# A change to a kernel

A Trainium2 kernel in raw Bass. Each change is traced through the code before it is run; then its result is given, and at the end why.

## The inputs

From the reference program:

~~~python
kernel_name = 'mk_adj_preln_d2_adj_r2_4ad4a1'
~~~

The reference program's inputs, by name, type and shape:

~~~text
x: float32 [16, 512, 384]
adj: float32 [16, 512, 512]
L0_gnn_Wl: float32 [2, 384, 384]
L0_gnn_bl: float32 [2, 384]
L0_gnn_Ws: float32 [2, 384, 384]
L0_gnn_bs: float32 [2, 384]
L0_gnn_Wr: float32 [2, 384, 384]
L0_gnn_br: float32 [2, 384]
L0_gnn_ln_w: float32 [2, 384]
L0_gnn_ln_b: float32 [2, 384]
L1_gnn_W_left: float32 [2, 384, 384]
L1_gnn_W_right: float32 [2, 384, 384]
L1_gnn_W_lin: float32 [2, 384, 384]
L1_gnn_b_lin: float32 [2, 384]
L1_gnn_ln_a: float32 [2, 384]
L1_gnn_ln_b: float32 [2, 384]
~~~

## The kernel

This version passes the check below. Parts that the changes do not touch are left out, as marked.

~~~python
from contextlib import ExitStack
import concourse.bass as bass
from concourse import mybir
ALU = mybir.AluOpType
ACT = mybir.ActivationFunctionType
AX_X = mybir.AxisListType.X
F32 = mybir.dt.float32
F32R = mybir.dt.float32r
P = 128
LAYERS = 4
SOFT, EXPL, BOTH = (0, 1), (2, 3), (0, 1, 2, 3)
PLAIN, MAXED = (0,), (1,)
NORM_EPS, ATT_EPS, SOFT_EPS, EXP_EPS = 1e-5, 1e-10, 1e-12, 1e-3
# ... lines 14 to 19 left out
        nxt, none_next = (l + 1) % LAYERS, last and l == LAYERS - 1
# ... lines 21 to 36 left out
    it, earlier = it if isinstance(it, tuple) else (it, 0)
    return (it, earlier + int(turns))
class Signal:
    def __init__(self, ctx, nc, name, keys, step=1, ahead=0, lead=0):
        self.sem = ctx.enter_context(nc.semaphore(name))
        self.index = {k: n for n, k in enumerate(keys)}
        assert len(self.index) == len(keys)
        self.turn, self.step, self.ahead, self.lead = len(keys), step, ahead, lead
# ... lines 45 to 47 left out
    def at(self, it, key, back=0):
        it, earlier = it if isinstance(it, tuple) else (it, 0)
        return (it + 1) * (self.turn * self.step) + (self.index[key] + 1 - back + (self.lead - earlier) * self.turn) * self.step
def program(nc, x, adj, adj_t, wl, bl, ws, bs, wr, br, ln_w, ln_b, w_left, w_right, w_lin, b_lin, ln_a, ln_b2, norm_t, out):
    G, S, D = x.shape
    NT, NC, PAIRS = S // P, D // P, G // 2
    DX = D + 2
    SCALE = float(D) ** -0.5
# ... lines 56 to 59 left out
    def keys(section, layers, n, loop=LOOP):
        return [(b, l, i) for s, b, l in loop if s == section and l in layers for i in range(n)]
    def jobs_of(s, b, l):
        soft = l in SOFT
# ... lines 64 to 96 left out
        held, before = {}, {}
# ... lines 98 to 102 left out
    ROW_KEYS = [(b, l, t) for s, b, l in LOOP if l in SOFT and s in "EF" for t in ([0] if s == "E" else range(1, NT))]
    MAX_KEYS = [(b, l, t) for b, l, t in ROW_KEYS if l in MAXED]
    V_KEYS = [(b, l, i) for k, b, l, i in jobs if k == "V"]
    with ExitStack() as ctx:
        def sb(name, shape, dt=F32):
            return ctx.enter_context(nc.sbuf_tensor(name, shape, dt))
        def signal(name, k, step=1, ahead=0, lead=0):
            return Signal(ctx, nc, name, k, step, ahead, lead)
        bank = [ctx.enter_context(nc.psum_tensor(f"bank{i}", [P, 512], F32)) for i in range(8)]
        xin = [sb(f"xin{b}", [P, NT, D]) for b in range(2)]
        xs = [sb(f"x{b}", [P, NT, D]) for b in range(2)]
        adjs = [sb(f"adj{b}", [P, NT, S]) for b in range(2)]
        adjt = [sb(f"adjT{b}", [P, NT, S]) for b in range(2)]
# ... lines 116 to 119 left out
        htf = sb("hTf", [P, HRING, S])
        e = sb("e", [P, NT, S])
        upper = sb("upper", [P, NT, P])
        lower = sb("lower", [P, NT, P])
        athi = sb("attThi", [P, NT + 1, S], F32R)
        atlo = sb("attTlo", [P, NT + 1, S], F32R)
        vhi = sb("vhi", [P, 2 * NT, DX], F32R)
        vlo = sb("vlo", [P, 2 * NT, DX], F32R)
        mhi = vhi[:, :, :].rearrange("p a b -> p (a b)")[:, 0:2 * NC * S].rearrange("p (m s) -> p m s", s=S)
        mlo = vlo[:, :, :].rearrange("p a b -> p (a b)")[:, 0:2 * NC * S].rearrange("p (m s) -> p m s", s=S)
# ... lines 130 to 137 stand in the diff
        bias = sb("bias", [P, 3, D])
        gb = sb("gb", [P, 2, D])
        gbt = sb("gbT", [P, 2, 2, NC])
        ident = sb("ident", [P, P])
        m_up = sb("m_up", [P, P])
        m_lo = sb("m_lo", [P, P])
        half = sb("half", [P, 2, NT])
        stats = sb("stats", [P, NT, 6])
        xstats = sb("xstats", [P, NT, 6])
        carrier = sb("carrier", [P, 1])
# ... lines 148 to 154 stand in the diff
        adj_in = [signal(f"adj_in{b}", ["a"], 16, 1) for b in range(2)]
        adjt_in = [signal(f"adjT_in{b}", ["a"], 16, 1) for b in range(2)]
        w_in = [signal(f"w_in{s}", [1, 2, 3, 0], 16, 1) for s in range(3)]
        bias_in = [signal(f"bias_in{s}", [1, 2, 3, 0] if s == 2 else [1, 0], 16, 1) for s in range(3)]
# ... lines 159 to 161 left out
        full = {k: signal("full_" + k, ROW_KEYS if k == "U" else [(b, l, i) for kk, b, l, i in jobs if kk == k], 1,
                          {"T": NC, "U": 1}.get(k, 0))
                for k in ("T", "U", "M", "V", "HS", "D", "C", "UA", "UB")}
# ... lines 165 to 168 left out
        relu_done = signal("relu_done", keys("T", BOTH, NC), 1, NC)
        hthi_done = signal("hThi_done", keys("T", BOTH, NC), 1, NC)
        htlo_done = signal("hTlo_done", keys("T", BOTH, NC), 1, NC)
        max_done = signal("max_done", MAX_KEYS)
        nmax_done = signal("nmax_done", MAX_KEYS)
        above_done = signal("above_done", keys("E", SOFT, 2), 1, 2)
        exp_done = signal("exp_done", keys("F", BOTH, NT))
        masked_done = signal("masked_done", keys("F", SOFT, NT))
        diag_done = signal("diag_done", keys("F", SOFT, NT))
# ... lines 178 to 188 stand in the diff
        dhi_done = signal("dhi_done", keys("D", SOFT, NT + 1))
        dlo_done = signal("dlo_done", keys("D", SOFT, NT + 1))
        mhi_done = signal("mhi_done", keys("E", EXPL, 2 * NC), lead=1)
        mlo_done = signal("mlo_done", keys("E", EXPL, 2 * NC))
        adjr_done = signal("adjR_done", keys("E", (2,), 1))
        adjl_done = signal("adjL_done", keys("E", EXPL, 1))
        adjl2_done = signal("adjL2_done", keys("E", EXPL, 1))
        right_done = signal("right_done", keys("F", EXPL, NT))
        left_done = signal("left_done", keys("F", EXPL, NT))
        scores_done = signal("scores_done", keys("F", EXPL, NT))
        weighted_done = signal("weighted_done", keys("F", EXPL, NT))
# ... lines 200 to 215 stand in the diff
        affine_done = signal("affine_done", keys("R", BOTH, NT), lead=3)
        resid_done = signal("resid_done", keys("R", BOTH, NT))
        x_keys = [(b, 0 if s == "X" else 1, t) for s, b, l in LOOP if s in "XN" for t in range(NT)]
# ... lines 219 to 222 left out
        xva_done = signal("xva_done", x_one, 1, 2)
        xroot_done = signal("xroot_done", x_one, 1, 2)
        xoff_done = signal("xoff_done", x_one, 1, 2)
# ... lines 226 to 232 stand in the diff
        def e_turn(it, b, l):
            return ago(it, (b, l) == (0, 0))
        def turns(eng, run, own, split_w=None):
            for s in own:
                s.credit(eng)
            for s in AHEAD:
                run(*s, -1, None)
            if split_w:
                for s in range(3):
                    split_w(s, 0, -1)
            for s in LOOP:
                run(*s, 0, False)
            with eng.Fori(1, PAIRS - 1) as it:
                for s in LOOP:
                    run(*s, it, False)
            for s in LAST:
                run(*s, PAIRS - 1, True)
# ... lines 250 to 263 left out
        def _(sp):
# ... lines 265 to 270 left out
            def load_x(b, pair, h):
                rows = x[pair * 2 + b].rearrange("(t p) d -> p t d", p=P)
# ... lines 273 to 291 left out
            def run(s, b, l, it, last):
                nxt = (l + 1) % LAYERS
                if s == "F" and b == 0 and l in (0, 2):
                    prev = ago(it, l == 0)
                    sp.wait_ge(affine_done.sem, affine_done.at(prev, (1, 3 if l == 0 else 1, NT - 1)))
                    g_, b_ = (ln_w, ln_b) if l == 0 else (ln_a, ln_b2)
                    sp.dma_start(gb[:, 0, :], g_[1:2, :].partition_broadcast(P)).then_inc(gb_in.sem, 16)
                    sp.dma_start(gb[:, 1, :], b_[1:2, :].partition_broadcast(P)).then_inc(gb_in.sem, 16)
                if s == "F" and b == 0:
                    for w in range(3):
# ... lines 302 to 314 stand in the diff
                        sp.wait_ge(resid_done.sem, resid_done.at(it, (b, l, tiles.stop - 1)))
                        load_x(b, it + 1, h)
                if s == "R" and l == LAYERS - 1:
                    rows = out[it * 2 + b].rearrange("(t p) d -> p t d", p=P)
                    for h, tiles in enumerate(HALVES):
                        sp.wait_ge(resid_done.sem, resid_done.at(it, (b, l, tiles.stop - 1)))
                        sp.dma_start(rows[:, tiles, :], xs[b][:, tiles, :]).then_inc(stored[b].sem, 16)
# ... lines 322 to 326 left out
            with sp.Fori(1, PAIRS - 1) as it:
                for s in LOOP:
                    run(*s, it, False)
            for s in LAST:
                run(*s, PAIRS - 1, True)
            for b in range(2):
                sp.wait_ge(stored[b].sem, stored[b].at(PAIRS - 1, "o"))
        @block.tensor
        def _(pe):
            before = {False: occupants(LOOP), True: occupants(LAST)}
            def open_bank(job, it, last):
                if last is not None:
# ... lines 339 to 345 stand in the diff
            def split_product(dst, terms, ready=None):
                total = 3 * len(terms)
                k = 0
                for n, (shi, slo, rhi, rlo) in enumerate(terms):
                    if ready:
                        ready(n)
                    for a, c in ((shi, rhi), (shi, rlo), (slo, rhi)):
                        ins = pe.matmul(dst, a, c, start=(k == 0), stop=(k == total - 1))
                        k += 1
                return ins
            def wait_h(b, l, it):
                pe.wait_ge(hthi_done.sem, hthi_done.at(it, (b, l, NC - 1)))
# ... lines 358 to 361 left out
            def rows_times_w(job, b, t, s, it, last):
                dst = open_bank(job, it, last)
                cols = slice(t * P, (t + 1) * P)
                split_product(dst[:, 0:D], [(hthi[b][:, c, cols], htlo[b][:, c, cols], whi[:, s, c, :], wlo[:, s, c, :])
                                            for c in range(NC)]).then_inc(full[job[0]].sem, 1)
            def complete_scores(b, l, it):
                pe.wait_ge(above_done.sem, above_done.at(e_turn(it, b, l), (b, l, 1)))
                for t in range(1, NT):
                    dst = bank[bank_of[("U", b, l, t)]]
                    for j in range(min(t, NT - 2)):
                        ins = pe.transpose(dst[:, j * P:(j + 1) * P], (upper, lower)[j][:, t - 1 - j, :], ident[:, :])
                    ins.then_inc(full["U"].sem, 1)
            def run(s, b, l, it, last):
                soft = l in SOFT
                for job in jobs_of(s, b, l):
# ... lines 377 to 385 left out
                        ins.then_inc(full["T"].sem, 1)
# ... lines 387 to 395 left out
                            ins.then_inc(full["U"].sem, 1)
# ... lines 397 to 407 left out
                                                  for c in range(NC)]).then_inc(full["M"].sem, 1)
# ... lines 409 to 419 left out
                    if kind in ("UA", "UB"):
# ... lines 421 to 423 left out
                        cols = slice(i * P, (i + 1) * P)
                        dst = open_bank(job, it, last)
# ... lines 426 to 428 left out
                    if kind == "D":
# ... lines 430 to 434 left out
                        dst = open_bank(job, it, last)
                        for t in range(NT):
                            src = lower[:, t, :] if i == DIAG else upper[:, t, :] if t == i else e[:, t, i * P:(i + 1) * P]
                            ins = pe.transpose(dst[:, t * P:(t + 1) * P], src, ident[:, :])
                        ins.then_inc(full["D"].sem, 1)
                    if kind == "C" and soft:
                        cols = slice(i * P, (i + 1) * P)
                        dst = open_bank(job, it, last)
                        pairs = [(j, j) for j in range(i, NT)] + [(DIAG, NT + i)] + [(j, NT + j) for j in range(i)]
                        def parts_ready(k):
                            a = pairs[k][0]
                            pe.wait_ge(dhi_done.sem, dhi_done.at(it, (b, l, a)))
                            pe.wait_ge(dlo_done.sem, dlo_done.at(it, (b, l, a)))
# ... lines 448 to 457 stand in the diff
                        dst = open_bank(job, it, last)
                        def rows_ready(j):
                            pe.wait_ge(ahi_done.sem, ahi_done.at(it, (b, l, j)))
                            pe.wait_ge(alo_done.sem, alo_done.at(it, (b, l, j)))
                            pe.wait_ge(vhi_done.sem, vhi_done.at(it, (b, l, j)))
                            pe.wait_ge(vlo_done.sem, vlo_done.at(it, (b, l, j)))
                        split_product(dst[:, 0:DX], [(athi[:, j, cols], atlo[:, j, cols], linhi[:, j, :], linlo[:, j, :])
                                                     for j in range(NT)], rows_ready if i == 0 else None).then_inc(full["C"].sem, 1)
            pe.wait_ge(masks_done, 3)
            pe.wait_ge(const_done, 3)
            turns(pe, run, [*full.values(), row1_done])
        def source_of(kind, b, l, i):
            return bank[bank_of[(kind, b, l, i)]]
        @block.scalar
        def _(act):
            def split_w(s, l, it):
                act.wait_ge(w_in[s].sem, w_in[s].at(it, l))
# ... lines 475 to 482 stand in the diff
                    if last is not None and b == 1:
                        act.wait_ge(relu_done.sem, relu_done.at(ago(it, 1), (0, 0, NC - 1)))
                    if last is not None:
                        act.wait_ge(gain_done.sem, gain_done.at(ago(it, b), (b, LAYERS - 1, NT - 1)))
                src = xin[b] if ph == 0 else xs[b]
                for t in range(NT):
                    act.activation(n[:, t, :], src[:, t, :], ACT.Identity, bias=xvec["off"][:, b, ph, t:t + 1],
                                   scale=xvec["root"][:, b, ph, t:t + 1]).then_inc(xnorm_done.sem, 1)
            def normalise(b, l, it):
                act.wait_ge(off_done.sem, off_done.at(it, (b, l, 0)))
                for t in range(NT):
                    act.activation(n[:, t, :], n[:, t, :], ACT.Identity, bias=vecs["off"][:, b, l, t:t + 1],
                                   scale=vecs["rs"][:, b, l, t:t + 1]).then_inc(norm_done.sem, 1)
            def softmax_exp(b, l, t, it):
                act.wait_ge(nmax_done.sem, nmax_done.at(e_turn(it, b, l) if t == 0 else it, (b, l, t)))
                act.activation(e[:, t, :], source_of("U", b, l, t)[:, :], ACT.Exp, bias=vecs["nmax"][:, b, l, t:t + 1],
                               scale=SCALE, accum_out=vecs["esum"][:, b, l, t:t + 1]).then_inc(exp_done.sem, 1)
            def plain_exp(b, l, t, it):
                act.wait_ge(full["U"].sem, full["U"].at(e_turn(it, b, l) if t == 0 else it, (b, l, t)))
                act.activation(e[:, t, :], source_of("U", b, l, t)[:, :], ACT.Exp, scale=SCALE,
                               accum_out=vecs["esum"][:, b, l, t:t + 1]).then_inc(exp_done.sem, 1)
# ... lines 504 to 514 left out
            def run(s, b, l, it, last):
# ... lines 516 to 523 left out
                        act.wait_ge(full["T"].sem, full["T"].at(it, (b, l, c)))
# ... lines 525 to 531 left out
                            act.activation(htf[:, relu_done.index[(b, l, c)] % HRING, :], source_of("T", b, l, c)[:, :], ACT.Relu).then_inc(relu_done.sem, 1)
                if s == "E" and not soft:
                    for i in range(2 * NC):
                        act.wait_ge(full["M"].sem, full["M"].at(it, (b, l, i)))
                        act.activation(mhi[:, i, :], source_of("M", b, l, i)[:, :], ACT.Copy).then_inc(mhi_done.sem, 1)
# ... lines 537 to 540 left out
                    act.wait_ge(full["U"].sem, full["U"].at(it, (b, l, 0)))
# ... lines 542 to 570 left out
                if s == "D" and l in MAXED:
                    for i in range(NT + 1):
                        act.wait_ge(full["D"].sem, full["D"].at(it, (b, l, i)))
                        act.activation(athi[:, i, :], source_of("D", b, l, i)[:, :], ACT.Copy).then_inc(dhi_done.sem, 1)
                if s == "K":
                    if b == 1:
                        k, i = ("HS", NT - 1) if soft else ("V", NT - 1)
# ... lines 578 to 605 stand in the diff
            def weigh(b, l, t, it):
                dve.wait_ge(exp_done.sem, exp_done.at(it, (b, l, t)))
                dve.tensor_tensor(e[:, t, :], e[:, t, :], adjt[b][:, t, :], ALU.mult).then_inc(weighted_done.sem, 1)
# ... lines 609 to 621 left out
                dve.tensor_scalar(xvec["va"][:, b, ph, :], xmv[:, b, ph, :, 1], NORM_EPS, None, ALU.add).then_inc(xva_done.sem, 1)
            def row_max(b, l, t, it):
                dve.wait_ge(full["U"].sem, full["U"].at(it, (b, l, t)))
                dve.tensor_reduce(vecs["rmax"][:, b, l, t:t + 1], source_of("U", b, l, t)[:, :], AX_X, ALU.max).then_inc(max_done.sem, 1)
                dve.wait_ge(max_done.sem, max_done.at(it, (b, l, t)))
                dve.tensor_scalar(vecs["nmax"][:, b, l, t:t + 1], vecs["rmax"][:, b, l, t:t + 1], -SCALE, None,
                                  ALU.mult).then_inc(nmax_done.sem, 1)
# ... lines 629 to 633 left out
                                         vecs["diag"][:, b, l, t:t + 1]).then_inc(diag_done.sem, 1)
# ... lines 635 to 641 left out
                dve.scalar_tensor_tensor(out=xvec["off"][:, b, ph, :], in0=xmv[:, b, ph, :, 0], scalar=-1.0,
                                         in1=xvec["root"][:, b, ph, :], op0=ALU.mult, op1=ALU.mult).then_inc(xoff_done.sem, 1)
# ... lines 644 to 654 left out
            def run(s, b, l, it, last):
# ... lines 656 to 673 left out
                        dve.tensor_tensor(mlo[:, i, :], source_of("M", b, l, i)[:, :], mhi[:, i, :].bitcast(F32),
                                          ALU.subtract).then_inc(mlo_done.sem, 1)
# ... lines 676 to 681 left out
                if s == "F" and soft:
                    if l in PLAIN:
# ... lines 684 to 689 left out
                    if (b, l) == (0, 0) and not in_first(it):
                        offset_x(1, 0, x_turn(it, 1, 0))
# ... lines 692 to 708 stand in the diff
                            for tile in {NT: (0, 1), NT + 1: (2, 3)}.get(i, ()):
                                stats_x(*beside, tile, x_turn(it, *beside))
                            if i == NT + 2:
                                aggregate_x(*beside, x_turn(it, *beside))
                        if l in PLAIN and 1 <= i <= NT:
                            diagonal_parts(b, l, i - 1, it)
                        if l in PLAIN and i > NT:
                            plain_att_lo(b, l, i - NT - 1, it)
                        if l in MAXED and i >= NT:
                            diagonal_parts(b, l, i - NT, it)
# ... lines 719 to 725 stand in the diff
                    for t in range(NT):
                        lo = t * P
                        dve.wait_ge(full["UA"].sem, full["UA"].at(it, (b, l, t)))
                        if t == 0:
                            dve.wait_ge(ahi_done.sem, ahi_done.at(it, (b, l, 0), 1))
                        ua, ub = (source_of(k, b, l, t) for k in ("UA", "UB"))
                        if t == 0:
                            dve.tensor_tensor(e[:, t, 0:P], ua[:, P:2 * P], adjs[b][:, t, 0:P], ALU.mult)
                            dve.tensor_tensor(lower[:, t, :], ua[:, 0:P], upper[:, t, :], ALU.mult).then_inc(left_done.sem, 1)
                            dve.wait_ge(full["UB"].sem, full["UB"].at(it, (b, l, t)))
                            dve.tensor_tensor(e[:, t, P:S], ub[:, 0:S - P], adjs[b][:, t, P:S], ALU.mult).then_inc(right_done.sem, 1)
                        elif t < NT - 1:
# ... lines 738 to 740 left out
                            off = group_width("UB", t) - (S - lo)
# ... lines 742 to 758 left out
                if s == "H" and l in PLAIN:
                    plain_att_lo(b, l, NT - 1, it)
                    plain_att_lo(b, l, DIAG, it)
                if s == "H" and soft:
                    dve.wait_ge(bias_in[2].sem, bias_in[2].at(w_turn(it, l), l))
# ... lines 764 to 785 stand in the diff
                        dve.tensor_tensor(atlo[:, i, :], source_of("D", b, l, i)[:, :], athi[:, i, :].bitcast(F32),
                                          ALU.subtract).then_inc(dlo_done.sem, 1)
                if s == "K":
                    if soft:
# ... lines 790 to 810 stand in the diff
                    dve.wait_ge(stats_done.sem, stats_done.at(it, (b, l, NT - 1)))
                    dve.tensor_copy(carrier[:, :], stats[:, NT - 1, 0:1])
                    for t in range(NT):
# ... lines 814 to 839 stand in the diff
                    if b == 1 and none_left(l, last):
                        aggregate_x(1, 0, it)
                if s == "R" and last and (b, l) == (1, LAYERS - 1):
# ... lines 843 to 848 left out
            dve.memset(half[:, 0, :], 0.5).then_inc(const_done, 1)
            dve.memset(half[:, 1, :], -0.5).then_inc(const_done, 1)
# ... lines 851 to 858 stand in the diff
        def _(pool):
# ... lines 860 to 870 stand in the diff
                                   ALU.pow).then_inc(xroot_done.sem, 1)
            def affine(b, l, it):
                pool.wait_ge(gb_in.sem, gb_in.at(it, l))
                for t in range(NT):
                    pool.wait_ge(gain_done.sem, gain_done.at(it, (b, l, t)))
                    pool.tensor_tensor(hs[:, t, :], hs[:, t, :], gb[:, 1, :], ALU.add).then_inc(affine_done.sem, 1)
# ... lines 877 to 879 left out
            def run(s, b, l, it, last):
                soft = l in SOFT
# ... lines 882 to 885 left out
                if s == "T":
                    for c in range(NC):
                        pool.wait_ge(hthi_done.sem, hthi_done.at(it, (b, l, c)))
                        pool.tensor_tensor(htlo[b][:, c, :], htf[:, relu_done.index[(b, l, c)] % HRING, :], hthi[b][:, c, :].bitcast(F32),
                                           ALU.subtract).then_inc(htlo_done.sem, 1)
                if s == "F" and soft:
# ... lines 892 to 898 stand in the diff
                            pool.wait_ge(lower_done.sem, lower_done.at(it, (b, l, t)))
                            pool.tensor_tensor(blk, blk, m_lo[:, :], ALU.mult).then_inc(upper_done.sem, 1)
                        if l in MAXED and i < NT:
                            pool.wait_ge(masked_done.sem, masked_done.at(it, (b, l, i)))
                            pool.tensor_tensor(upper[:, i, :], diagonal(e)[i], m_up[:, :], ALU.mult).then_inc(upper_done.sem, 1)
                if s == "E" and not soft:
                    if l == 2:
                        pool.wait_ge(masked_done.sem, masked_done.at(it, (b, 1, NT - 1)))
                        for blk in diagonal(adjs[b]):
                            ins = pool.tensor_tensor(blk, blk, m_up[:, :], ALU.mult)
                        ins.then_inc(adjr_done.sem, 1)
# ... lines 910 to 912 left out
                        pool.wait_ge(full["D"].sem, full["D"].at(it, (1, 1, NT)))
                    for t, blk in enumerate(diagonal(adjt[b])):
                        ins = pool.tensor_tensor(upper[:, t, :], blk, m_up[:, :], ALU.mult)
                    ins.then_inc(adjl_done.sem, 1)
                    pool.wait_ge(adjl_done.sem, adjl_done.at(it, (b, l, 0)))
                    for t, blk in enumerate(diagonal(adjt[b])):
                        ins = pool.tensor_tensor(upper[:, t, :], blk, upper[:, t, :], ALU.subtract)
                    ins.then_inc(adjl2_done.sem, 1)
                if s == "F" and not soft:
                    for t in range(NT):
                        if t == 2 and beside:
                            root_x(*beside, it)
# ... lines 925 to 942 stand in the diff
                    if b == 1:
                        split_w(2, (l + 1) % LAYERS, it)
                if s == "R" and last and (b, l) == (1, LAYERS - 1):
# ... lines 946 to 951 left out
            for m, op, sign in ((ident, ALU.is_equal, 1), (m_up, ALU.is_gt, 1), (m_lo, ALU.is_gt, -1)):
                pool.affine_select(out=m[:, :], in_=m[:, :], compare_op=op, fill=0.0, base=0,
# ... lines 954 to 960 stand in the diff
def kernel(**inputs):
    import numpy as _np
    import concourse.bacc as _bacc
# ... lines 964 to 985 left out
~~~

## The check

Each version is built for the chip and then run in the instruction-level simulator with its race detector on. The run must end, and the outputs must be finite and agree with the reference within bounds. A version can fail by a data race, a semaphore race, a deadlock, NaN or inf, wrong values, a read of memory that it has not written, or a refusal by the build. The simulator fills memory that was never written with NaN and refuses most reads of bytes that still belong to an earlier tile.

## Change 1, to the kernel above

~~~diff
--- before.py
+++ after.py
@@ -130,8 +130,7 @@
         linhi = sb("linhi", [P, NT, DX], F32R)
         linlo = sb("linlo", [P, NT, DX], F32R)
         hs = sb("hs", [P, NT, D])
-        RING = 4
-        biased = sb("biased", [P, RING, D])
+        sums = sb("sums", [P, NT, 2])
         whi = sb("whi", [P, 3, NC, D], F32R)
         wlo = sb("wlo", [P, 3, NC, D], F32R)
         wraw = sb("wraw", [P, 3, NC, D])
@@ -148,7 +147,7 @@
         diag_scratch = sb("diag_scratch", [P, P])
         mv = sb("mv", [P, 2, LAYERS, NT, 2])
         vecs = {k: sb(k, [P, 2, LAYERS, NT]) for k in
-                ("rmax", "nmax", "esum", "dsum", "diag", "den", "rec", "rec2", "va", "vb", "root", "rs", "off")}
+                ("rmax", "nmax", "esum", "diag", "den", "rec", "va", "vb", "root", "rs", "off")}
         xmv = sb("xmv", [P, 2, 2, NT, 2])
         xvec = {k: sb("x" + k, [P, 2, 2, NT]) for k in ("va", "root", "off")}
         x_in = [[signal(f"x_in{b}_{h}", ["x"], 16, 1) for h in range(2)] for b in range(2)]
@@ -178,11 +177,12 @@
         upper_done = signal("upper_done", keys("F", SOFT, NT))
         lower_done = signal("lower_done", keys("F", SOFT, NT))
         den_done = signal("den_done", keys("H", SOFT, 1))
-        rec_done = signal("rec_done", keys("H", MAXED, 1))
-        rec2_done = signal("rec2_done", keys("H", MAXED, 1))
         ones_done = signal("ones_done", [0])
-        row_den_done = signal("row_den_done", keys("K", PLAIN, NT))
-        biased_done = signal("biased_done", V_KEYS)
+        row_den_done = signal("row_den_done", keys("K", SOFT, NT))
+        left_den_done = signal("left_den_done", keys("K", SOFT, NT))
+        sums_done = signal("sums_done", keys("K", BOTH, NT))
+        left_bias_done = signal("left_bias_done", keys("K", SOFT, NT), lead=6)
+        right_bias_done = signal("right_bias_done", keys("K", SOFT, NT), lead=6)
         vhi_done = signal("vhi_done", V_KEYS)
         vlo_done = signal("vlo_done", V_KEYS)
         hs_done = signal("hs_done", keys("H", SOFT, NT))
@@ -200,16 +200,14 @@
         ahi_done = signal("ahi_done", keys("F", EXPL, NT), lead=2)
         alo_done = signal("alo_done", keys("F", EXPL, NT))
         rsum_done = signal("rsum_done", keys("K", EXPL, NT), lead=5)
-        rrec_done = signal("rrec_done", keys("K", EXPL, NT), lead=5)
-        ctx_done = signal("ctx_done", keys("K", SOFT, NT))
-        ectx_done = signal("ectx_done", keys("K", EXPL, NT), lead=4)
+        ctx_done = signal("ctx_done", keys("K", BOTH, NT), lead=4)
         stats_done = signal("stats_done", keys("K", BOTH, NT))
         aggr_done = signal("aggr_done", keys("K", BOTH, NT))
         va_done = signal("va_done", keys("K", BOTH, 1))
         vb_done = signal("vb_done", keys("K", SOFT, 1))
         root_done = signal("root_done", keys("K", BOTH, 1))
         eps_done = signal("eps_done", keys("K", EXPL, 1))
-        rs_done = signal("rs_done", keys("K", (1, 2, 3), 1))
+        rs_done = signal("rs_done", keys("K", EXPL, 1))
         off_done = signal("off_done", keys("K", BOTH, 1))
         norm_done = signal("norm_done", keys("K", BOTH, NT))
         gain_done = signal("gain_done", keys("R", BOTH, NT))
@@ -226,7 +224,7 @@
         xnorm_done = signal("xnorm_done", [(b, ph, t) for b, ph in z_one for t in range(NT)], 1, NT)
         whi_done = [signal(f"whi_done{s}", [1, 2, 3, 0], 1, 1) for s in range(3)]
         wlo_done = [signal(f"wlo_done{s}", [1, 2, 3, 0], 1, 1) for s in range(3)]
-        empties = {"T": relu_done, "U": exp_done, "M": mlo_done, "V": biased_done, "HS": hs_done,
+        empties = {"T": relu_done, "U": exp_done, "M": mlo_done, "V": vlo_done, "HS": hs_done,
                    "D": dlo_done, "UA": left_done, "UB": right_done}
         def w_turn(it, l):
             return ago(it, l == 0)
@@ -302,13 +300,11 @@
                         sp.wait_ge(whi_done[w].sem, whi_done[w].at(w_turn(it, l), l))
                         sp.wait_ge(wlo_done[w].sem, wlo_done[w].at(w_turn(it, l), l))
                         load_w(w, nxt, it)
-                if s == "H" and b == 1:
-                    if l in SOFT:
-                        sp.wait_ge(hs_done.sem, hs_done.at(it, (1, l, NT - 1)))
-                    else:
-                        sp.wait_ge(biased_done.sem, biased_done.at(it, (1, l, NT - 1)))
+                if s == "L" and b == 1:
+                    used = right_bias_done if l in SOFT else ctx_done
+                    sp.wait_ge(used.sem, used.at(it, (1, l, NT - 1)))
                     for w in range(3):
-                        if w == 2 or nxt in SOFT:
+                        if (w == 2 or nxt in SOFT) and not (last and l == LAYERS - 1):
                             load_bias(w, nxt)
                 if s == "R" and l == 1 and not last:
                     for h, tiles in enumerate(HALVES):
@@ -339,7 +335,7 @@
                     (k, b, l, i), turn = before[last][job]
                     if (k, b, l) == ("U", 0, 0):
                         turn -= 1
-                    s = empties[k] if k != "C" else ctx_done if l in SOFT else ectx_done
+                    s = empties[k] if k != "C" else ctx_done
                     if not (k == "M" and job[0] in ("UA", "UB")):
                         pe.wait_ge(s.sem, s.at(ago(it, turn), (b, l, i)))
                 return bank[bank_of[job]]
@@ -448,10 +444,9 @@
                             if k == 0:
                                 pe.wait_ge(vhi_done.sem, vhi_done.at(it, (b, l, 2 * NT - 1)))
                                 pe.wait_ge(vlo_done.sem, vlo_done.at(it, (b, l, 2 * NT - 1)))
-                        width = DX if l in PLAIN else D
                         if i == 0 and (b, l) == (0, 0):
                             pe.wait_ge(ones_done.sem, ones_done.at(it, 0))
-                        split_product(dst[:, 0:width], [(athi[:, a, cols], atlo[:, a, cols], vhi[:, v, 0:width], vlo[:, v, 0:width])
+                        split_product(dst[:, 0:DX], [(athi[:, a, cols], atlo[:, a, cols], vhi[:, v, :], vlo[:, v, :])
                                                         for a, v in pairs], parts_ready if i == 0 else None).then_inc(full["C"].sem, 1)
                     if kind == "C" and not soft:
                         cols = slice(i * P, (i + 1) * P)
@@ -475,8 +470,8 @@
                 act.activation(whi[:, s], wraw[:, s], ACT.Copy).then_inc(whi_done[s].sem, 1)
             def value_hi(b, l, i, it):
                 dst = vhi[:, i, 0:D] if l in SOFT else linhi[:, i, 0:D]
-                act.wait_ge(biased_done.sem, biased_done.at(it, (b, l, i)))
-                act.activation(dst, biased[:, biased_done.index[(b, l, i)] % RING, :], ACT.Copy).then_inc(vhi_done.sem, 1)
+                act.wait_ge(full["V"].sem, full["V"].at(it, (b, l, i)))
+                act.activation(dst, source_of("V", b, l, i)[:, 0:D], ACT.Copy).then_inc(vhi_done.sem, 1)
             def normalise_x(b, ph, it, last):
                 act.wait_ge(xoff_done.sem, xoff_done.at(x_turn(it, b, ph), (b, ph)))
                 if ph == 0:
@@ -578,28 +573,16 @@
                         act.wait_ge(full[k].sem, full[k].at(it, (b, l, i)))
                         for w in range(3):
                             split_w(w, (l + 1) % LAYERS, it)
-                    if last and (b, l) == (1, 3):
-                        act.wait_ge(gain_done.sem, gain_done.at(it, (0, 3, NT - 1)))
-                    if not soft:
-                        for t in range(NT):
-                            act.wait_ge(rrec_done.sem, rrec_done.at(it, (b, l, t)))
-                            act.activation(n[:, t, :], source_of("C", b, l, t)[:, 0:D], ACT.Copy,
-                                           scale=vecs["rec"][:, b, l, t:t + 1]).then_inc(ectx_done.sem, 1)
                 if s == "L" and not (l in EXPL and b == 0 or l in (1, 2) and b == 1):
                     normalise(b, l, it)
             act.wait_ge(gbt_in, 16)
-            turns(act, run, [relu_done, above_done, exp_done, vhi_done, dhi_done, mhi_done, ahi_done, ectx_done, norm_done, xnorm_done, *whi_done], split_w)
+            turns(act, run, [relu_done, above_done, exp_done, vhi_done, dhi_done, mhi_done, ahi_done, norm_done, xnorm_done, *whi_done], split_w)
         @block.vector
         def _(dve):
-            def add_bias(b, l, i, it):
-                slot = i // NT if l in SOFT else 2
-                dve.wait_ge(full["V"].sem, full["V"].at(it, (b, l, i)))
-                if i % NT == 0:
-                    dve.wait_ge(bias_in[slot].sem, bias_in[slot].at(w_turn(it, l), l))
-                dve.wait_ge(vhi_done.sem, vhi_done.at(it, (b, l, i), RING))
-                dve.wait_ge(vlo_done.sem, vlo_done.at(it, (b, l, i), RING))
-                dve.tensor_tensor(biased[:, biased_done.index[(b, l, i)] % RING, :], source_of("V", b, l, i)[:, 0:D],
-                                  bias[:, slot, :], ALU.add).then_inc(biased_done.sem, 1)
+            def value_lo(b, l, i, it):
+                hi, dst = (vhi[:, i, 0:D], vlo[:, i, 0:D]) if l in SOFT else (linhi[:, i, 0:D], linlo[:, i, 0:D])
+                dve.wait_ge(vhi_done.sem, vhi_done.at(it, (b, l, i)))
+                dve.tensor_tensor(dst, source_of("V", b, l, i)[:, 0:D], hi.bitcast(F32), ALU.subtract).then_inc(vlo_done.sem, 1)
             def att_lo(b, l, t, it):
                 dve.wait_ge(ahi_done.sem, ahi_done.at(it, (b, l, t)))
                 dve.tensor_tensor(atlo[:, t, :], e[:, t, :], athi[:, t, :].bitcast(F32), ALU.subtract).then_inc(alo_done.sem, 1)
@@ -692,17 +675,17 @@
                     for t in range(1, NT if l in MAXED else 1):
                         row_max(b, l, t, it)
                     for i in range(2 * NT):
-                        add_bias(b, l, i, it)
+                        value_lo(b, l, i, it)
                         if i == 0 and (b, l) == (0, 0):
-                            dve.memset(vhi[:, :, D:DX].bitcast(F32), 1.0)
+                            for side in range(2):
+                                rows = slice(side * NT, (side + 1) * NT)
+                                dve.memset(vhi[:, rows, D + side:D + side + 1].bitcast(F32), 1.0)
+                                dve.memset(vhi[:, rows, D + 1 - side:D + 2 - side].bitcast(F32), 0.0)
                             dve.memset(vlo[:, :, D:DX].bitcast(F32), 0.0).then_inc(ones_done.sem, 1)
-                        if i < NT and l in PLAIN:
+                        if i < NT:
                             dve.wait_ge(exp_done.sem, exp_done.at(it, (b, l, i)))
-                            dve.tensor_tensor(e[:, i, :], e[:, i, :], adjt[b][:, i, :], ALU.mult).then_inc(masked_done.sem, 1)
-                        elif i < NT:
-                            dve.wait_ge(exp_done.sem, exp_done.at(it, (b, l, i)))
-                            dve.tensor_tensor_reduce(e[:, i, :], e[:, i, :], adjs[b][:, i, :], 1.0, 0.0, ALU.mult, ALU.add,
-                                                     v["dsum"][:, i:i + 1]).then_inc(masked_done.sem, 1)
+                            dve.tensor_tensor(e[:, i, :], e[:, i, :], (adjt if l in PLAIN else adjs)[b][:, i, :],
+                                              ALU.mult).then_inc(masked_done.sem, 1)
                         if guest and 1 <= i <= NT:
                             residual(guest[0], guest[1], i - 1, guest[2])
                         if beside:
@@ -719,7 +702,7 @@
                     if beside:
                         offset_x(*beside, x_turn(it, *beside))
                 if s == "F" and not soft:
-                    add_bias(b, l, 0, it)
+                    value_lo(b, l, 0, it)
                     if l == 2:
                         dve.wait_ge(adjr_done.sem, adjr_done.at(it, (b, l, 0)))
                     dve.wait_ge(adjl2_done.sem, adjl2_done.at(it, (b, l, 0)))
@@ -764,22 +747,16 @@
                     for t in range(NT):
                         dve.wait_ge(full["HS"].sem, full["HS"].at(it, (b, l, t)))
                         dve.tensor_tensor(hs[:, t, :], source_of("HS", b, l, t)[:, 0:D], bias[:, 2, :], ALU.add).then_inc(hs_done.sem, 1)
-                    if l in PLAIN:
-                        dve.wait_ge(diag_done.sem, diag_done.at(it, (b, l, NT - 1)))
-                    dve.scalar_tensor_tensor(out=v["den"], in0=v["esum"], scalar=ATT_EPS, in1=v["diag" if l in PLAIN else "dsum"],
+                    dve.wait_ge(diag_done.sem, diag_done.at(it, (b, l, NT - 1)))
+                    dve.scalar_tensor_tensor(out=v["den"], in0=v["esum"], scalar=ATT_EPS, in1=v["diag"],
                                              op0=ALU.mult, op1=ALU.add).then_inc(den_done.sem, 1)
-                if s == "H" and l in MAXED:
-                    dve.wait_ge(den_done.sem, den_done.at(it, (b, l, 0)))
-                    dve.reciprocal(v["rec"], v["den"]).then_inc(rec_done.sem, 1)
-                    dve.wait_ge(rec_done.sem, rec_done.at(it, (b, l, 0)))
-                    dve.tensor_tensor(v["rec2"], v["rec"], v["rec"], ALU.mult).then_inc(rec2_done.sem, 1)
                 if s == "H" and not soft:
-                    add_bias(b, l, 1, it)
+                    value_lo(b, l, 1, it)
                     weigh(b, l, NT - 1, it)
                     att_lo(b, l, NT - 2, it)
-                    add_bias(b, l, 2, it)
+                    value_lo(b, l, 2, it)
                     att_lo(b, l, NT - 1, it)
-                    add_bias(b, l, 3, it)
+                    value_lo(b, l, 3, it)
                 if s == "D" and l in MAXED:
                     for i in range(NT + 1):
                         dve.wait_ge(dhi_done.sem, dhi_done.at(it, (b, l, i)))
@@ -790,21 +767,36 @@
                         dve.wait_ge(hs_done.sem, hs_done.at(it, (b, l, NT - 1)))
                         dve.wait_ge(diag_done.sem, diag_done.at(it, (b, l, NT - 1)))
                         dve.wait_ge(den_done.sem, den_done.at(it, (b, l, 0)))
+                        for w in range(2):
+                            dve.wait_ge(bias_in[w].sem, bias_in[w].at(w_turn(it, l), l))
+                    else:
+                        dve.wait_ge(bias_in[2].sem, bias_in[2].at(w_turn(it, l), l))
                     for t in range(NT):
                         dve.wait_ge(full["C"].sem, full["C"].at(it, (b, l, t)))
-                        if l in PLAIN:
-                            dve.tensor_tensor(v["rec"][:, t:t + 1], source_of("C", b, l, t)[:, D:D + 1], v["den"][:, t:t + 1],
-                                              ALU.add).then_inc(row_den_done.sem, 1)
+                        c = source_of("C", b, l, t)
                         if soft:
+                            dve.tensor_tensor(v["rec"][:, t:t + 1], c[:, D:D + 1], v["den"][:, t:t + 1], ALU.add).then_inc(left_den_done.sem, 1)
+                            dve.tensor_copy(sums[:, t, :], c[:, D:DX]).then_inc(sums_done.sem, 1)
+                            dve.wait_ge(left_den_done.sem, left_den_done.at(it, (b, l, t)))
+                            dve.tensor_tensor(v["rec"][:, t:t + 1], c[:, D + 1:DX], v["rec"][:, t:t + 1], ALU.add).then_inc(row_den_done.sem, 1)
                             dve.scalar_tensor_tensor(out=n[:, t, :], in0=hs[:, t, :], scalar=v["diag"][:, t:t + 1],
-                                                     in1=source_of("C", b, l, t)[:, 0:D], op0=ALU.mult, op1=ALU.add).then_inc(ctx_done.sem, 1)
+                                                     in1=c[:, 0:D], op0=ALU.mult, op1=ALU.add).then_inc(ctx_done.sem, 1)
+                            dve.wait_ge(sums_done.sem, sums_done.at(it, (b, l, t)))
                             dve.wait_ge(ctx_done.sem, ctx_done.at(it, (b, l, t)))
+                            dve.scalar_tensor_tensor(out=n[:, t, :], in0=bias[:, 0, :], scalar=sums[:, t, 0:1], in1=n[:, t, :],
+                                                     op0=ALU.mult, op1=ALU.add).then_inc(left_bias_done.sem, 1)
+                            dve.wait_ge(left_bias_done.sem, left_bias_done.at(it, (b, l, t)))
+                            dve.scalar_tensor_tensor(out=n[:, t, :], in0=bias[:, 1, :], scalar=sums[:, t, 1:2], in1=n[:, t, :],
+                                                     op0=ALU.mult, op1=ALU.add).then_inc(right_bias_done.sem, 1)
+                            dve.wait_ge(right_bias_done.sem, right_bias_done.at(it, (b, l, t)))
                         else:
-                            dve.tensor_scalar(v["den"][:, t:t + 1], source_of("C", b, l, t)[:, D:D + 1], ATT_EPS, None,
-                                              ALU.add).then_inc(rsum_done.sem, 1)
-                            dve.wait_ge(rsum_done.sem, rsum_done.at(it, (b, l, t)))
-                            dve.reciprocal(v["rec"][:, t:t + 1], v["den"][:, t:t + 1]).then_inc(rrec_done.sem, 1)
-                            dve.wait_ge(ectx_done.sem, ectx_done.at(it, (b, l, t)))
+                            dve.tensor_copy(sums[:, t, 0:1], c[:, D:D + 1]).then_inc(sums_done.sem, 1)
+                            dve.tensor_scalar(v["den"][:, t:t + 1], c[:, D:D + 1], ATT_EPS, EXP_EPS,
+                                              ALU.add, ALU.mult).then_inc(rsum_done.sem, 1)
+                            dve.wait_ge(sums_done.sem, sums_done.at(it, (b, l, t)))
+                            dve.scalar_tensor_tensor(out=n[:, t, :], in0=bias[:, 2, :], scalar=sums[:, t, 0:1], in1=c[:, 0:D],
+                                                     op0=ALU.mult, op1=ALU.add).then_inc(ctx_done.sem, 1)
+                            dve.wait_ge(ctx_done.sem, ctx_done.at(it, (b, l, t)))
                         dve.bn_stats(stats[:, t, :], n[:, t, :]).then_inc(stats_done.sem, 1)
                         if b == 1 and none_left(l, last):
                             stats_x(1, 0, t, it)
@@ -814,26 +806,20 @@
                         dve.bn_aggr(mv[:, b, l, t, :], stats[:, t, :]).then_inc(aggr_done.sem, 1)
                     dve.wait_ge(aggr_done.sem, aggr_done.at(it, (b, l, NT - 1)))
                     mean, var = mv[:, b, l, :, 0], mv[:, b, l, :, 1]
-                    if l in PLAIN:
+                    if soft:
                         dve.wait_ge(row_den_done.sem, row_den_done.at(it, (b, l, NT - 1)))
                         dve.scalar_tensor_tensor(out=v["va"], in0=v["rec"], scalar=SOFT_EPS, in1=v["rec"],
                                                  op0=ALU.mult, op1=ALU.mult).then_inc(va_done.sem, 1)
                         dve.wait_ge(va_done.sem, va_done.at(it, (b, l, 0)))
                         dve.tensor_tensor(v["vb"], var, v["va"], ALU.add).then_inc(vb_done.sem, 1)
                         dve.wait_ge(root_done.sem, root_done.at(it, (b, l, 0)))
-                    elif soft:
-                        dve.tensor_tensor(v["va"], var, v["rec2"], ALU.mult).then_inc(va_done.sem, 1)
-                        dve.wait_ge(va_done.sem, va_done.at(it, (b, l, 0)))
-                        dve.tensor_scalar(v["vb"], v["va"], SOFT_EPS, None, ALU.add).then_inc(vb_done.sem, 1)
-                        dve.wait_ge(root_done.sem, root_done.at(it, (b, l, 0)))
-                        dve.tensor_tensor(v["rs"], v["root"], v["rec"], ALU.mult).then_inc(rs_done.sem, 1)
                     else:
                         dve.tensor_scalar(v["va"], var, float(D) / (D - 1), None, ALU.mult).then_inc(va_done.sem, 1)
+                        dve.wait_ge(rsum_done.sem, rsum_done.at(it, (b, l, NT - 1)))
                         dve.wait_ge(root_done.sem, root_done.at(it, (b, l, 0)))
-                        dve.tensor_scalar(v["vb"], v["root"], EXP_EPS, None, ALU.add).then_inc(eps_done.sem, 1)
+                        dve.tensor_tensor(v["vb"], v["root"], v["den"], ALU.add).then_inc(eps_done.sem, 1)
                         dve.wait_ge(eps_done.sem, eps_done.at(it, (b, l, 0)))
                         dve.reciprocal(v["rs"], v["vb"]).then_inc(rs_done.sem, 1)
-                    if l not in PLAIN:
                         dve.wait_ge(rs_done.sem, rs_done.at(it, (b, l, 0)))
                     dve.scalar_tensor_tensor(out=v["off"], in0=mean, scalar=-1.0, in1=v["rs"],
                                              op0=ALU.mult, op1=ALU.mult).then_inc(off_done.sem, 1)
@@ -851,8 +837,8 @@
             dve.memset(linhi[:, :, D:DX].bitcast(F32), 1.0).then_inc(const_done, 1)
             dve.memset(linlo[:, :, D:DX].bitcast(F32), 0.0).then_inc(const_done, 1)
             dve.wait_ge(masks_done, 3)
-            turns(dve, run, [hthi_done, max_done, nmax_done, masked_done, diag_done, lower_done, den_done, rec_done, rec2_done, biased_done, ones_done, row_den_done,
-                             hs_done, dlo_done, mlo_done, right_done, left_done, weighted_done, gain_done, alo_done, rsum_done, rrec_done, ctx_done,
+            turns(dve, run, [hthi_done, max_done, nmax_done, masked_done, diag_done, lower_done, den_done, vlo_done, sums_done, left_den_done, left_bias_done, right_bias_done, ones_done, row_den_done,
+                             hs_done, dlo_done, mlo_done, right_done, left_done, weighted_done, gain_done, alo_done, rsum_done, ctx_done,
                              stats_done, aggr_done, va_done, vb_done, eps_done, rs_done, off_done, resid_done,
                              xstats_done, xaggr_done, xva_done, xoff_done])
         @block.gpsimd
@@ -860,11 +846,6 @@
             def split_w(s, l, it):
                 pool.wait_ge(whi_done[s].sem, whi_done[s].at(it, l))
                 pool.tensor_tensor(wlo[:, s], wraw[:, s], whi[:, s].bitcast(F32), ALU.subtract).then_inc(wlo_done[s].sem, 1)
-            def value_lo(b, l, i, it):
-                hi, dst = (vhi[:, i, 0:D], vlo[:, i, 0:D]) if l in SOFT else (linhi[:, i, 0:D], linlo[:, i, 0:D])
-                pool.wait_ge(vhi_done.sem, vhi_done.at(it, (b, l, i)))
-                pool.tensor_tensor(dst, biased[:, biased_done.index[(b, l, i)] % RING, :], hi.bitcast(F32),
-                                   ALU.subtract).then_inc(vlo_done.sem, 1)
             def root_x(b, ph, it):
                 pool.wait_ge(xva_done.sem, xva_done.at(it, (b, ph)))
                 pool.tensor_tensor(xvec["root"][:, b, ph, :], xvec["va"][:, b, ph, :], half[:, 1, :],
@@ -892,7 +873,6 @@
                     for i in range(2 * NT):
                         if i == 2 * NT - 1 and beside:
                             root_x(*beside, x_turn(it, *beside))
-                        value_lo(b, l, i, it)
                         if l in PLAIN and 1 <= i <= NT:
                             t, blk = i - 1, diagonal(e)[i - 1]
                             pool.wait_ge(diag_done.sem, diag_done.at(it, (b, l, t)))
@@ -925,18 +905,13 @@
                         blk = diagonal(e)[t]
                         pool.wait_ge(right_done.sem, right_done.at(it, (b, l, t)))
                         pool.tensor_tensor(blk, blk, lower[:, t, :], ALU.add).then_inc(scores_done.sem, 1)
-                        if t == 0:
-                            value_lo(b, l, 0, it)
-                if s == "H" and not soft:
-                    for t in range(1, NT):
-                        value_lo(b, l, t, it)
                 if s == "K":
                     if b == 1:
                         split_w(0, (l + 1) % LAYERS, it)
                         split_w(1, (l + 1) % LAYERS, it)
                     src = vb_done if soft else va_done
                     pool.wait_ge(src.sem, src.at(it, (b, l, 0)))
-                    pool.tensor_tensor(vecs["rs" if l in PLAIN else "root"][:, b, l, :], vecs["vb" if soft else "va"][:, b, l, :],
+                    pool.tensor_tensor(vecs["rs" if soft else "root"][:, b, l, :], vecs["vb" if soft else "va"][:, b, l, :],
                                        half[:, 1 if soft else 0, :], ALU.pow).then_inc(root_done.sem, 1)
                     if b == 1 and none_left(l, last):
                         root_x(1, 0, it)
@@ -954,7 +929,7 @@
                                    pattern=[[sign, P]], channel_multiplier=-sign).then_inc(masks_done, 1)
             pool.wait_ge(masks_done, 3)
             pool.wait_ge(const_done, 4)
-            turns(pool, run, [htlo_done, upper_done, vlo_done, adjr_done, adjl_done, adjl2_done, scores_done,
+            turns(pool, run, [htlo_done, upper_done, adjr_done, adjl_done, adjl2_done, scores_done,
                               root_done, affine_done, xroot_done, *wlo_done], split_w)
 _NAMES = ["L0_gnn_Wl", "L0_gnn_bl", "L0_gnn_Ws", "L0_gnn_bs", "L0_gnn_Wr", "L0_gnn_br", "L0_gnn_ln_w", "L0_gnn_ln_b",
           "L1_gnn_W_left", "L1_gnn_W_right", "L1_gnn_W_lin", "L1_gnn_b_lin", "L1_gnn_ln_a", "L1_gnn_ln_b"]
~~~

### Trace

1. Hunks in order.
 - Buffers: `biased` and its ring leave; `sums` [P, NT, 2] arrives; vectors `dsum` and `rec2` leave.
 - Signals: `rec_done`, `rec2_done`, `biased_done`, `rrec_done`, `ectx_done` leave. `left_den_done`, `sums_done`, `left_bias_done`, `right_bias_done` arrive. `row_den_done` covers SOFT, `ctx_done` BOTH, `rs_done` EXPL.
 - `empties["V"]` becomes `vlo_done`; C banks are always freed by `ctx_done`.
 - SP: bias reload moves from section H to L.
 - PE: soft C is DX wide in every layer.
 - ACT: `value_hi` reads the V bank; the explicit K copy into `n` and a `gain_done` wait leave.
 - DVE: `add_bias` becomes `value_lo`; ones columns are split by side; masking is a plain multiply; denominators, bias products and explicit normalisation change.
 - Pool: loses `value_lo`, writes `rs` for all soft layers. Credit lists follow.

2. Column layout. The tile map `{NT: (0, 1), NT + 1: (2, 3)}` gives NT = 4. For side 0, rows 0..3 get 1.0 in column D and 0.0 in D+1. For side 1, rows 4..7 get 1.0 in D+1 and 0.0 in D (`D + 1 - side` = D). The C pairs are `(j, j)` for j >= i, `(DIAG, NT + i)`, and `(j, NT + j)` for j < i. At i = 0 that is values 0,1,2,3,4; at i = 2, values 2,3,6,4,5; at i = 3, values 3,7,4,5,6. So column D holds the left weight sum and D+1 the right sum. The old slot was `i // NT`, so bias 0 belongs to the left side and bias 1 to the right, as the new products use them.

3. Do the new columns survive into layer 1? `mhi` and `mlo` are views of the same storage and can cover these columns, but they are written only for EXPL layers, after layer 1. `vhi_done` writes touch `0:D` only. The memsets repeat at every (0,0), and PE waits `ones_done` before its first C there. Only the last memset increments, as the earlier pair also did on this in-order queue. Their start follows `vhi_done` (0,0,0), hence `full["V"]`, hence the PE matmuls issued before that V job. The Trainium skill's TensorE page says matmuls complete in program order. No NaN source is found here.

4. Soft arithmetic. `rec` becomes left + right + `den`, with `den` = esum*ATT_EPS + diag. The strict upper and strict lower parts plus the diagonal equal the old `dsum` for MAXED. `va` = rec*SOFT_EPS*rec, `vb` = var + va, and pool raises it to -0.5 straight into `rs`. That is the old formula multiplied through by the denominator. `off` follows the `root_done` wait. For MAXED, H now waits `diag_done` NT-1 before reading `diag`, whose keys already cover SOFT.

5. Explicit arithmetic. The old result was (x-m)r / (std*r + EXP_EPS), r = 1/(sum+ATT_EPS). Multiplying through gives (x-m)/(std + EXP_EPS*(sum+ATT_EPS)). The new `den` is exactly `(c + ATT_EPS) * EXP_EPS`, `vb` adds root to it after waits on `rsum_done` and `root_done`, and `rs` is its reciprocal. `linhi` columns are 1.0 and `linlo` 0.0 from the constants, so column D is the row sum that multiplies bias 2.

6. Same-engine reads after writes. The Vector page of the skill says consecutive DVE instructions are not a safe read-after-write. Each consumer has its wait: `left_den_done` before the second addition, `sums_done` before the scalars, `ctx_done` before the left bias, `left_bias_done` before the right, `right_bias_done` before `bn_stats`, and `ctx_done` in the explicit branch. Every instruction has at most one PSUM tensor input. In-place `n` has the same pattern in and out.

7. Bank release. A V bank is read by ACT, then by DVE after `vhi_done`; `vlo_done` is the last reader. In a soft C bank the two denominator additions, the `sums` copy and the context product are queued in that order and the last increments `ctx_done`. The explicit order is copy, `den`, `ctx`. No reader trails the release.

8. Who else touches `n` now that DVE writes it in explicit K? Layer-3 gain of batch 0 is DVE's own earlier read, so ACT's deleted `gain_done` wait needs a wait of DVE's own in its place: the one for `affine_done`, which pool raises after it has waited for `gain_done`. A transpose of the prenormalised `n` is followed by `relu_done`, which the DVE-owned `hthi_done` work must consume as it reads `htf`. ACT's next write, `normalise`, waits `off_done`, after the statistics. The body of DVE's T section is left out, so this rests on `hthi_done` being in DVE's list.

9. Bias reload. For l = 0 (next 1) slots 0, 1, 2 load; for l = 1 and l = 2 slot 2 only; for l = 3 slots 0, 1, 2. This matches the keys [1, 0] and [1, 2, 3, 0]. `right_bias_done` at (1, l, 3) follows the last reads of slots 0, 1 and of `hs_done`'s slot 2; explicit slot 2 is last read at `ctx_done`. Could DVE need the next bias before K(1,l)? ACT splits the next weights in K(1,l), so the products of (0,l+1) lie beyond it. In the last turn the l = 3 reload is skipped and nobody waits for it.

10. ACT no longer waits on DVE before `vhi` or `linhi`. Could it overwrite rows C still reads? It waits `full["V"]`, and PE completes matmuls in order, so C of the previous batch must precede V in PE order. The job list is left out; section order K then F gives that. The printed lines show no inversion.

11. Deadlock. DVE now waits `vhi_done` i inside F before masking row i, and before `left_done` of tile 0 in explicit F. In explicit F a cycle would come if ACT placed `value_hi` 0 behind exp 0, since `scores_done` 0 needs `right_done` 0, which follows `value_lo` 0. ACT's F order is left out. In H the DVE sequence value 1, weigh 3, att_lo 2, value 2, att_lo 3, value 3 matches a natural ACT order. This remains the largest open risk.

12. Credits. `vlo_done` moved from the pool list to DVE's; all four new signals are listed; `ectx_done` left ACT's list. Every printed mention of a removed name is gone. Semaphores fall by one, and `sums` takes 32 bytes per partition while the ring of four D-wide rows is freed.

13. Forecast: the algebra, releases and waits close where printed. The riskiest new access is DVE's wait on `vhi_done` ahead of the explicit products, with DVE's direct write of `n` next, closed by `relu_done` and `affine_done`. A hang through the unprinted ACT order is the main alternative. A pass is expected.

Verdict before the run: it passes the check (chance of passing: 70 in 100).

### Result

The version passed the check.

## Why change 1 passed

A near version failed with a data race:

~~~text
RaceCondition: Single-core race (core 0)
READ(bias) without proper synchronization with prior op WRITE(bias) that updates bias_in0 to 48, but this READ only waited on bias_in0 >= 32. The prior op is SDMA packets on HWDGE queue of SP (qSPDynamicHW) engines 0,1,2,3,4,5,6,7,8,9,10,11,12,13,14,15 (#20 on engine 0).
Prior Instruction I-89 :  SP DMACopy wait:S[ctx_done]>=168 out=[dt.float32@bias_set:[[1152, 128], [1, 384]]] in=[dt.float32@in_L0_gnn_bl_dram_set+384:[[0, 128], [1, 384]]] queue=qSPDynamicHW mode=Copy oob_is_err=True cce_op=AluOpType.bypass single_packet=False ant_dge_precooked=True  update:S[bias_in0]+=16
[cut]
~~~

From that version to this one:

~~~diff
--- before.py
+++ after.py
@@ -302,5 +302,6 @@
                         load_w(w, nxt, it)
                 if s == "L" and b == 1:
-                    sp.wait_ge(ctx_done.sem, ctx_done.at(it, (1, l, NT - 1)))
+                    used = right_bias_done if l in SOFT else ctx_done
+                    sp.wait_ge(used.sem, used.at(it, (1, l, NT - 1)))
                     for w in range(3):
                         if (w == 2 or nxt in SOFT) and not (last and l == LAYERS - 1):
~~~

The riskiest place is the reload of `bias` by SP in section L. The change adds DVE reads of `bias[:, 0, :]` and `bias[:, 1, :]` in K after `ctx_done`: for each tile, `left_bias_done` and then `right_bias_done` follow it. SP must therefore wait for the last of them. The line that does this is `used = right_bias_done if l in SOFT else ctx_done`. In an explicit layer the product that reads slot 2 itself increments `ctx_done`, so that signal suffices.

The near version waited on `ctx_done` in every layer. With NT = 4 the printed `ctx_done>=168` is 32 + 8 + 128, the key (1, 0, 3) at turn 0. A layer 0 reader of slot 0 at that turn waits for `bias_in0` >= 32, and the reload for layer 1 brings it to 48, as the message says. The message prints the reader only as READ(bias); it is likely the left product of batch 1's last tile. That product waits for the same `ctx_done` value, so it and DMA I-89 were both free to go.

The deciding rule, from the code and the message, is that a reload by SP must wait on a signal that follows the last DVE read of the buffer.

On a chip. No chip run of this version is shown, and a pass in the simulator leaves that open.

The trace in hindsight. The forecast was right. Step 9 decided it: `right_bias_done` at (1, l, 3) follows the last reads of slots 0 and 1, and `ctx_done` follows the explicit read of slot 2.

Step 7 is false in "the two denominator additions, the `sums` copy and the context product are queued in that order". The code queues left addition, `sums` copy, second addition, context product. The release by the last reader is unaffected.

The pass settles, in the simulator, the hang doubt of step 11 and the doubts of steps 8 and 10. Step 8 rested on the left-out T section, step 10 on the left-out job list, and step 11 on ACT's left-out F order.

To carry over. When a change moves reads of a DMA-reloaded buffer later on an engine, check that the reload waits on a signal that follows the last such read in each branch, not on one incremented by an earlier instruction of the same tile.
